# A change to a kernel

A Trainium2 kernel in raw Bass. Each change is traced through the code before it is run; then its result is given, and at the end why.

## The inputs

From the reference program:

~~~python
kernel_name = 'mk_recurrent_d2_jaxref_r8_9d55b3'
~~~

The reference program's inputs, by name, type and shape:

~~~text
L0_attn_x: float32 [1, 2048, 128]
L0_attn_W: float32 [256, 128]
L0_ffn_conv_w: float32 [128, 128, 3]
L0_ffn_conv_b: float32 [128]
L0_ffn_wqkv: float32 [384, 128]
L0_ffn_bqkv: float32 [384]
L0_ffn_wo: float32 [128, 128]
L0_ffn_bo: float32 [128]
L0_ffn_ln1_g: float32 [128]
L0_ffn_ln1_b: float32 [128]
L0_ffn_gate_w: float32 [128, 8]
L0_ffn_gate_b: float32 [8]
L0_ffn_w1: float32 [8, 128, 512]
L0_ffn_b1: float32 [8, 512]
L0_ffn_w2: float32 [8, 512, 128]
L0_ffn_b2: float32 [8, 128]
L0_ffn_ln2_g: float32 [128]
L0_ffn_ln2_b: float32 [128]
L1_attn_w_norm: float32 [128]
L1_attn_W_in: float32 [512, 128]
L1_attn_W_dt: float32 [256, 256]
L1_attn_b_dt: float32 [256]
L1_attn_W_out: float32 [128, 256]
L1_ffn_Wr: float32 [128, 16]
L1_ffn_br: float32 [16]
L1_ffn_W1: float32 [16, 128, 512]
L1_ffn_W3: float32 [16, 128, 512]
L1_ffn_W2: float32 [16, 512, 128]
L1_ffn_gamma: float32 [16, 128]
L1_ffn_beta: float32 [16, 128]
~~~

## The kernel

This version passes the check below. Parts that the changes do not touch are left out, as marked.

~~~python
from contextlib import ExitStack
import concourse.bass as bass
from concourse import mybir
ALU = mybir.AluOpType
ACT = mybir.ActivationFunctionType
AX = mybir.AxisListType
F32 = mybir.dt.float32
BF16 = mybir.dt.bfloat16
U32 = mybir.dt.uint32
P = 128
N = 2048
T = N // P
CH = 512
C = N // CH
TC = CH // P
EPS = 1e-5
H = 16
DH = P // H
PARTS = 3
# ... lines 20 to 24 left out
VROW = DH + 1
VW = 32
QUADS = P // VW
BLOCKS = C * H
STEPS = TC * BLOCKS
LEAD = 8
SLOTS = 3
EARLY = 3
# ... lines 33 to 41 stand in the diff
for _name, _w in (("ident", P), ("conv", 3 * P), ("qkv", 3 * P), ("gru", 2 * P),
                  ("wo", P), ("gate", E0), ("wr", E1), ("win", 2 * INNER), ("wdt", 2 * INNER),
# ... lines 44 to 48 left out
COLS = {}
_at = 0
for _name, _w in (("conv_b", 1), ("bq", 1), ("bk", 1), ("b1", E0 * FT), ("b_dt", 2), ("w_norm", 1),
                  ("ln1_g", 1), ("ln1_b", 1), ("token", T), ("spare", NT), ("bo", 1)):
    COLS[_name] = (_at, _at + _w)
    _at += _w
COLS_W = _at
# ... lines 56 to 62 stand in the diff
W_ALL = 3 * F1
PICK = 32
class Chain:
    def __init__(self, eng, sem):
        self.eng, self.sem, self.base, self.n = eng, sem, 0, 0
    def did(self, ins):
        ins.then_inc(self.sem, 1)
        self.n += 1
    def settle(self):
        self.eng.wait_ge(self.sem, self.base + self.n)
    def step(self, ins):
        self.did(ins)
        self.settle()
    def total(self):
        return self.base + self.n
    def at(self, count):
        self.base, self.n = count, 0
class Order:
    def __init__(self, *steps):
        self.at = {step: i + 1 for i, step in enumerate(steps)}
        self.total = len(steps)
    def n(self, step, c):
        return self.at[step, c]
class Steps:
    def __init__(self, **steps):
        self.banks, self.before, at = steps, {}, 0
        for name, n in steps.items():
            self.before[name] = at
            at += n
        self.total = at
    def n(self, step, c=None):
        return self.before[step] + (self.banks[step] if c is None else c + 1)
def bank_of(n):
    return (n - 1) % 8
def build(nc, x, mats, cols, rows, b2, gains, pick, tri, ones, w1, w2, w_all, out):
    with ExitStack() as ctx:
        def sb(name, shape, dt=F32):
            return ctx.enter_context(nc.sbuf_tensor(name, shape, dt))
# ... lines 101 to 108 stand in the diff
        big = sb("big", [P, E1 * W_ALL])
        q_all = big[:, 0:H * N // 2].bitcast(BF16).rearrange("p (h n) -> p h n", h=H)
        k_all = big[:, H * N // 2:H * N // 2 + H * KEYS // 2].bitcast(BF16).rearrange("p (h n) -> p h n", h=H)
# ... lines 112 to 116 left out
        late = sb("late", [P, N])
        gate_c = late
        ones_row = sb("ones_row", [1, P])
        v_cols = sb("v_cols", [P, T * H * VROW + VW])
        V = v_cols[:, 0:T * H * VROW].rearrange("p (t h w) -> p t h w", t=T, h=H)
        o_sum = sb("o_sum", [P, 2, CH])
# ... lines 123 to 125 left out
        col_sb = sb("col_sb", [P, COLS_W])
# ... lines 127 to 141 left out
        m_turned = sb("m_turned", [P, 2, VW], BF16)
        zeros = sb("zeros", [P, TC])
# ... lines 144 to 150 stand in the diff
        gate_p = sb("gate_p", [P, T, E0])
        gate_rest = sb("gate_rest", [P, T, E0])
# ... lines 153 to 158 left out
        xn2 = xn
# ... lines 160 to 163 left out
        lam = [tmpT, ctx_sb[:, :, :].rearrange("p t d -> p (t d)")]
        z_tmp = [w1_buf[:, 0, :], w1_buf[:, 1, :], w2_buf[:, 0, :], w2_buf[:, 1, :]]
# ... lines 166 to 171 left out
        rp, place = (route[:, i * T * E1:(i + 1) * T * E1].rearrange("p (t e) -> p t e", t=T) for i in range(2))
        tot, upto = (route[:, i * T * E1:(i + 1) * T * E1].rearrange("p (e t) -> p e t", t=T) for i in range(2, 4))
# ... lines 174 to 179 stand in the diff
        hot_w = late[:, N // 2:N // 2 + T * 2 * E1].rearrange("p (t e) -> p t e", t=T)
        hot_wT = ctx_sb[0:2 * E1, :, :].rearrange("p t d -> p (t d)")
# ... lines 182 to 184 left out
        end = sb("end", [P, E1])
        pos = sb("pos", [P, 2, T])
# ... lines 187 to 209 stand in the diff
        m_dram = nc.dram_tensor("m_dram", [BLOCKS, P, VW], BF16, kind="Internal").ap()
        o_dram = nc.dram_tensor("o_dram", [C, P, H, CH], F32, kind="Internal").ap()
# ... lines 212 to 214 left out
        def col(name, i=0):
            return col_sb[:, COLS[name][0] + i:COLS[name][0] + i + 1]
        def row(name):
            return row_sb[:, ROWS[name][0]:ROWS[name][1]]
        ident = mat("ident")
# ... lines 220 to 224 left out
        cols_in = sem("cols_in")
        rows_in = sem("rows_in")
        consts_set = sem("consts_set")
        dve_chain = sem("dve_chain")
        pool_chain = sem("pool_chain")
# ... lines 230 to 257 left out
        pv_done = sem("pv_done")
# ... lines 259 to 282 left out
        h_dve = sem("h_dve")
        p_mm = sem("p_mm")
# ... lines 285 to 291 stand in the diff
        rms_inv = sem("rms_inv")
        h_norm = sem("h_norm")
        h_norm_pool = sem("h_norm_pool")
        route_exp = sem("route_exp")
        mask_set = sem("mask_set")
# ... lines 297 to 308 stand in the diff
        g_mm = sem("g_mm")
        g_act = sem("g_act")
        g_dve = sem("g_dve")
        gt_mm = sem("gt_mm")
        gt_act = sem("gt_act")
        yt_mm = sem("yt_mm")
        yt_dve = sem("yt_dve")
# ... lines 316 to 323 stand in the diff
        hot_act = sem("hot_act")
        shift_mm = sem("shift_mm")
# ... lines 326 to 343 left out
        POST_MM = Steps(O=C, Y=C, G=1, p=C, s=2)
        P_BANKS, S_BANKS = (1, 2, 3, 7), (6, 0)
        POST_ACT = Steps(Y=C, p=C, s=2)
# ... lines 347 to 355 stand in the diff
            return b // H, b % H
        def key_tile(s, r):
# ... lines 358 to 371 left out
        def load_chunk(eng, qc, p):
            a = (0, 0, 0, 1, 1, 1, 2)[p]
            at = slice(qc * CH, (qc + 1) * CH)
            for g in range(2):
                rows_of = slice(g * GROUP + p * DH, g * GROUP + (p + 1) * DH)
                eng.dma_start(q_all[rows_of, :, at], parts_dram[0, a, :, at].rearrange("(h d) n -> d h n", h=H))\
                    .then_inc(chunk_in, 16)
# ... lines 379 to 385 stand in the diff
            for c in range(C):
                sp.dma_start(x_sb[:, c * TC:(c + 1) * TC, :], xv[:, c * TC:(c + 1) * TC, :]).then_inc(x_in[c], 16)
# ... lines 388 to 396 left out
            sp.wait_ge(proj_act, PROJ.n("K", C - 1))
# ... lines 398 to 463 left out
            for k in range(4):
                w = E1 * W_ALL // 4
                sp.dma_start(big[:, k * w:(k + 1) * w], w_all[:, k * w:(k + 1) * w]).then_inc(wall_in, 16)
            for e in range(2, E0, 2):
                for par in range(2):
                    sp.wait_ge(h_mm, C * FT * (e + par - 1))
# ... lines 470 to 491 stand in the diff
            for c in range(C):
                for k, y in enumerate((y1, y2)):
                    at = k * N + c * CH
                    sp.dma_start(y[:, c * TC:(c + 1) * TC, :],
                                 yt_dram[at:at + CH, :].rearrange("(t p) d -> p t d", p=P)).then_inc(rows_back[c], 16)
# ... lines 497 to 502 left out
        def _(pool):
            ch = Chain(pool, pool_chain)
            nc.gpsimd.memset(xnT[:, 0:1], 0.0).then_inc(edges_set, 1)
            pool.wait_ge(edges_set, 1)
            nc.gpsimd.memset(xnT[:, N + 1:N + 2], 0.0).then_inc(edges_set, 1)
# ... lines 508 to 512 left out
            ch.step(nc.gpsimd.memset(v_cols[:, T * H * VROW:T * H * VROW + VW], 0.0))
            nc.gpsimd.memset(ones_row[:, :], 1.0).then_inc(consts_set, 1)
# ... lines 515 to 532 stand in the diff
                ch.step(nc.gpsimd.tensor_tensor(sT[:, at], sT[:, at], sig_h[:, at], ALU.add))
                nc.gpsimd.tensor_tensor(sT[:, at], sT[:, at], gate_z[:, at], ALU.mult).then_inc(gru_mix, 1)
            def split_maxima(b):
# ... lines 536 to 547 left out
                nc.gpsimd.tensor_tensor(m_cols[:, 2 * TC:3 * TC], m_rest[:, :], zeros[:, :], ALU.add).then_inc(mp_ready, 1)
# ... lines 549 to 558 left out
            def scale_sum(qc):
                at = slice(qc * CH, (qc + 1) * CH)
                pool.wait_ge(inv_back, 16 * (qc + 1))
                nc.gpsimd.tensor_tensor(ctxT[:, at], ctxT[:, at], o_inv, ALU.mult).then_inc(ctx_ready, 1)
# ... lines 563 to 567 left out
            for b in range(BLOCKS):
# ... lines 569 to 580 left out
                if b > H and b % H == 12:
# ... lines 582 to 612 stand in the diff
            act.dma_start(mat_sb[:, P:MATS_1], mats[:, P:MATS_1]).then_inc(mats_in, 16)
            act.dma_start(col_sb[:, :], cols[:, :]).then_inc(cols_in, 16)
# ... lines 615 to 621 left out
            nc.scalar.copy(ident_bf[:, :], ident).then_inc(identb_set, 1)
            def copy_turned(c):
# ... lines 624 to 627 left out
                nc.scalar.copy(xnT[:, 1 + c * CH:1 + (c + 1) * CH], PS[:, bank_of(n), :]).then_inc(proj_act, 1)
# ... lines 629 to 774 left out
            for c in range(C):
                act.wait_ge(second_mm, SECOND_MM.n("B", c))
                nc.scalar.activation(hT[:, c * CH:(c + 1) * CH], PS[:, bank_of(SECOND_MM.n("B", c)), :], ACT.Copy,
                                     scale=col("w_norm")).then_inc(second_act, 1)
            for j in range(2):
                for c in range(C):
                    n = SECOND_MM.n("UW"[j], c)
                    act.wait_ge(second_mm, n)
                    nc.scalar.activation(u[j][:, c * CH:(c + 1) * CH], PS[:, bank_of(n), :], ACT.Silu)\
                        .then_inc(second_act, 1)
            for j in range(2):
                for c in range(C):
                    n = SECOND_MM.n("M", j * C + c)
                    act.wait_ge(second_mm, n)
                    if j:
                        act.wait_ge(te_set, 1)
                    nc.scalar.activation(lam[j][:, c * CH:(c + 1) * CH], PS[:, bank_of(n), :], ACT.Sigmoid,
                                         bias=col("b_dt", j)).then_inc(second_act, 1)
            act.wait_ge(pos_set, 1)
            act.wait_ge(hot_w_set, 2)
            for j in range(2):
                for c in range(C):
# ... lines 797 to 845 stand in the diff
            act.wait_ge(yt_mm, NT)
            act.wait_ge(g_mm, NT)
            for c in range(C):
                act.wait_ge(shift_mm, c + 1)
                nc.scalar.copy(chunk_shift(c), PS[:, C + c, :].rearrange("p (t d) -> p t d", t=TC)).then_inc(shift_act, 1)
# ... lines 851 to 855 left out
        def _(dve):
# ... lines 857 to 1031 left out
            v.tensor_tensor(rp[:, :, :], PS[:, bank_of(SECOND_MM.n("L")), 0:T * E1].rearrange("p (t e) -> p t e", e=E1),
                            row("br").unsqueeze(1).broadcast_to([P, T, E1]), ALU.add).then_inc(second_dve, 1)
# ... lines 1034 to 1052 left out
                ch.did(v.tensor_tensor(hot[:, k, :, :], row("iota")[:, 0:E1].unsqueeze(1).broadcast_to([P, T, E1]),
                                       over_e(top_f[:, k, :]), ALU.is_equal))
# ... lines 1055 to 1063 left out
            ch.step(v.tensor_scalar(te_thr[:, :], row("iota")[:, 0:T], float(P), None, ALU.mult))
# ... lines 1065 to 1075 left out
            v.tensor_tensor(place[:, :, :], upto[:, :, :].rearrange("p e t -> p t e"), kb[:, 0, :, :],
                            ALU.add).then_inc(second_dve, 1)
            dve.wait_ge(second_dve, SECOND_DVE.n("K"))
# ... lines 1079 to 1108 stand in the diff
                v.tensor_tensor(chunk(s1, c), PS[:, bank_of(n), :].rearrange("p (t d) -> p t d", t=TC),
# ... lines 1110 to 1177 stand in the diff
                dve.wait_ge(shift_act, c + 1)
                g1, g2 = (PS[:, 2 * c:2 * c + 2, :].rearrange("p b (i w) -> p (b i) w", i=2)[:, :, i * P:(i + 1) * P]
# ... lines 1180 to 1184 left out
                v.tensor_tensor(chunk(y1, c), chunk(y1, c), chunk_shift(c), ALU.add).then_inc(mixed, 1)
            for c in range(C):
                dve.wait_ge(silu1, c + 1)
                ch.step(v.tensor_tensor(chunk(y1, c), chunk(y1, c), chunk(s1, c), ALU.mult))
                v.tensor_tensor(chunk(x_sb, c), chunk(x_sb, c), chunk(y1, c), ALU.add).then_inc(done, 1)
        @block.tensor
        def _(pe):
            pe.wait_ge(ident_in, 16)
            def transposes(c):
                def mms(bank):
                    for i in range(TC):
                        pe.wait_ge(xn_ready, c * TC + i + 1)
                        last = pe.transpose(bank[:, i * P:(i + 1) * P], xn[:, c * TC + i, :], ident)
                    return last
                return mms
            def conv(c):
                def mms(bank):
                    pe.wait_ge(proj_act, PROJ.n("T", min(c + 1, C - 1)))
                    for k in range(3):
                        last = pe.matmul(bank, mat("conv")[:, k * P:(k + 1) * P], xnT[:, c * CH + k:c * CH + k + CH],
# ... lines 1205 to 1210 left out
            def values(c):
                def mms(bank):
                    pe.matmul(bank, ones_row[:, :], row("bv")[0:1, :], start=True, stop=False)
                    for i in range(TC):
                        t = c * TC + i
                        last = pe.matmul(bank[:, i * P:(i + 1) * P], xcT[:, t * P:(t + 1) * P],
# ... lines 1217 to 1219 left out
            def first(step, c, mms):
# ... lines 1221 to 1319 left out
            def fill(step, c, mms):
                mms(PS[:, bank_of(POST_MM.n(step, c)), :]).then_inc(post_mm, 1)
# ... lines 1322 to 1346 left out
                fill("Y", c, turn_tiles(lambda i: x1[:, c * TC + i, :]))
# ... lines 1348 to 1376 left out
            def fill(step, c, mms):
                mms(PS[:, bank_of(SUM_MM.n(step, c)), :]).then_inc(sum_mm, 1)
            def turn_sum(c):
                pe.wait_ge(r_dve, c + 1)
                fill("R", c, turn_tiles(lambda i: ctxT[:, (c * TC + i) * P:(c * TC + i + 1) * P]))
# ... lines 1382 to 1396 left out
            for c in range(C):
                def mms(bank):
                    for i in range(TC):
                        last = pe.transpose(bank[0:E0, i * P:(i + 1) * P], gate_p[:, c * TC + i, :], ident)
# ... lines 1401 to 1404 left out
            for c in range(2):
                def mms(bank):
                    for i in range(2 * TC):
                        last = pe.transpose(bank[0:PARTS * PICK, i * P // 2:(i + 1) * P // 2].bitcast(BF16),
# ... lines 1409 to 1423 left out
                fill("S", c, turn_tiles(lambda i: sT[:, (c * TC + i) * P:(c * TC + i + 1) * P]))
            def fill(step, c, mms):
                mms(PS[:, bank_of(SECOND_MM.n(step, c)), :]).then_inc(second_mm, 1)
            pe.wait_ge(sum_act, C)
            pe.wait_ge(sum_dve, C)
            def logits(c):
                pe.wait_ge(second_act, SECOND_ACT.n("A", c))
                for t in range(c * TC, (c + 1) * TC):
                    last = pe.matmul(PS[:, bank_of(SECOND_MM.n("L")), t * E1:(t + 1) * E1], xn2T[:, t * P:(t + 1) * P],
# ... lines 1433 to 1436 left out
                fill("A", c, turn_tiles(lambda i: xn2[:, c * TC + i, :]))
# ... lines 1438 to 1445 left out
                fill("B", c, turn_tiles(lambda i: hN[:, c * TC + i, :]))
            def from_h(part, c):
                return lambda bank: pe.matmul(bank, mat("win")[:, part * P:(part + 1) * P],
                                              hT[:, c * CH:(c + 1) * CH], start=True, stop=True)
# ... lines 1450 to 1460 left out
            for c in range(C):
                if c == C - 1:
                    pe.wait_ge(second_act, SECOND_ACT.n("U", 0))
                fill("W", c, from_h(1, c))
            for j in range(2):
                for c in range(C):
                    def mms(bank):
                        for i in range(2):
                            at = (i * 2 + j) * P
                            last = pe.matmul(bank, mat("wdt")[:, at:at + P], u[i][:, c * CH:(c + 1) * CH],
# ... lines 1471 to 1473 left out
                    if j == 0:
                        pe.wait_ge(second_act, SECOND_ACT.n("W", c))
# ... lines 1476 to 1485 stand in the diff
                        at = slice((c * TC + i) * P, (c * TC + i + 1) * P)
                        for j in range(2):
# ... lines 1488 to 1552 stand in the diff
            pe.wait_ge(g_dve, NT)
            for c in range(C):
                for i in range(TC):
                    mm = pe.transpose(PS[0:2 * E1, c, i * P:(i + 1) * P], hot_w[:, c * TC + i, :], ident)
                mm.then_inc(hot_mm, 1)
            pe.wait_ge(yt_dve, NT)
            pe.wait_ge(xt_act, NT)
            for c in range(C):
                pe.wait_ge(hot_act, c + 1)
                for i in range(TC):
                    at = slice((c * TC + i) * P, (c * TC + i + 1) * P)
                    mm = pe.matmul(PS[:, C + c, i * P:(i + 1) * P], hot_wT[:, at], gains_sb[:, 2 * P:3 * P],
                                   start=True, stop=True)
                mm.then_inc(shift_mm, 1)
# ... lines 1567 to 1572 left out
def kernel(**inputs):
# ... lines 1574 to 1588 left out
    cols = {"conv_b": g["L0_ffn_conv_b"][:, None], "bq": bqkv[0][:, None], "bk": bqkv[1][:, None],
# ... lines 1590 to 1592 left out
            "token": np.arange(N, dtype=np.float32).reshape(T, P).T,
# ... lines 1594 to 1600 stand in the diff
    w_all = np.concatenate([g["L1_ffn_W1"], g["L1_ffn_W3"], tiles(g["L1_ffn_W2"])], axis=2)
    pick = np.zeros((PARTS, PICK, E0, P), np.uint16)
# ... lines 1603 to 1627 left out
~~~

## The check

Each version is built for the chip and then run in the instruction-level simulator with its race detector on. The run must end, and the outputs must be finite and agree with the reference within bounds. A version can fail by a data race, a semaphore race, a deadlock, NaN or inf, wrong values, a read of memory that it has not written, or a refusal by the build. The simulator fills memory that was never written with NaN and refuses most reads of bytes that still belong to an earlier tile.

## Change 1, to the kernel above

~~~diff
--- before.py
+++ after.py
@@ -33,9 +33,10 @@
 E0, F0 = 8, 512
 E1, F1 = 16, 512
 FT = F0 // P
-LOOP = 8
-NT = LOOP * -(-((2 * N + (P - 1) * E1) // P) // LOOP)
-ROW_W = P + 2
+NT = 16 * -(-((2 * N + (P - 1) * E1) // P) // 16)
+GROUPS = [*(range(i, i + 4) for i in range(0, NT - 4, 4)), range(NT - 4, NT - 2), range(NT - 2, NT - 1),
+          range(NT - 1, NT)]
+XT, RING = 4, 16
 INNER = 2 * P
 MATS = {}
 _at = 0
@@ -56,7 +57,7 @@
 ROWS = {}
 _at = 0
 for _name, _w in (("bv", CH), ("ln2_g", P), ("ln2_b", P),
-                  ("gate_b", E0), ("br", E1), ("iota", NT)):
+                  ("gate_b", E0), ("br", E1), ("iota", P)):
     ROWS[_name] = (_at, _at + _w)
     _at += _w
 ROWS_W = _at
@@ -101,8 +102,7 @@
         def sem(name):
             return ctx.enter_context(nc.semaphore(name))
         x_sb = sb("x_sb", [P, T, P])
-        xn_rows = sb("xn_rows", [P, T, ROW_W])
-        xn = xn_rows[:, :, 0:P]
+        xn = sb("xn", [P, T, P])
         xnT = sb("xnT", [P, N + 2])
         sT = sb("sT", [P, N])
         xcT = sb("xcT", [P, N])
@@ -144,7 +144,7 @@
         den = sb("den", [P, QUADS, CH // 8])
         probs = [ctx_sb[:, :, :].rearrange("p t d -> p (t d)").rearrange("p (s q) -> p s q", s=TC),
                  xnT[:, 0:N].rearrange("p (s q) -> p s q", s=TC),
-                 xn_rows[:, :, :].rearrange("p t d -> p (t d)")[:, 0:N].rearrange("p (s q) -> p s q", s=TC)]
+                 xn[:, :, :].rearrange("p t d -> p (t d)").rearrange("p (s q) -> p s q", s=TC)]
         ctxT = tmpT
         x1 = xn
         x1T = xnT[:, 0:N]
@@ -174,6 +174,15 @@
         rs = sb("rs", [P, T])
         top = sb("top", [P, T, 8])
         top_i = sb("top_i", [P, T, 8], U32)
+        near_i, far_i = (gate_rest[:, :, :].rearrange("p t e -> p (t e)")[:, i * 2 * T:(i + 1) * 2 * T].bitcast(U32)
+                         .rearrange("p (k t) -> p k t", k=2) for i in range(2))
+        slots = den[:, :, :].rearrange("p a q -> p (a q)")
+        found, slot_f = slots[:, 0:2 * NT], slots[:, 2 * NT:3 * NT]
+        near, far = (slots[:, at:at + 2 * T].rearrange("p (k t) -> p k t", k=2) for at in (3 * NT, 3 * NT + 2 * T))
+        in_tile = v_cols[:, 0:T * P].bitcast(BF16).rearrange("p (k t r) -> p k t r", k=2, t=T)
+        of_tile = [a.bitcast(BF16).rearrange("p (t n) -> p t n", t=T) for a in (
+            late[:, 0:T * NT], o_sum[:, :, :].rearrange("p a q -> p (a q)")[:, 0:T * NT])]
+        dest, token = (gate_p[:, :, :].rearrange("p t e -> p (t e)")[:, i * NT:(i + 1) * NT].bitcast(U32) for i in range(2))
         top_f = sb("top_f", [P, 2, T])
         wgt = sb("wgt", [P, 2, T])
         hot = w2_buf[:, 0, :].rearrange("p (k t e) -> p k t e", k=2, t=T)
@@ -187,23 +196,18 @@
         pos_i = sb("pos_i", [P, 2, T], U32)
         te_thr = sb("te_thr", [P, T])
         te = sb("te", [P, NT])
-        other = sb("other", [P, 4])
-        dest_f = sb("dest_f", [P, NT])
-        dest = sb("dest", [P, LOOP], U32)
         te_i = sb("te_i", [1, NT], U32)
         te_cmp = hN[:, 0:NT * E1 // P, :].rearrange("p a b -> p (a b)").rearrange("p (t e) -> p t e", e=E1)
-        xt = late[:, 0:4 * ROW_W].rearrange("p (s w) -> p s w", s=4)
+        xt = late[:, 0:XT * P].rearrange("p (s w) -> p s w", s=XT)
         xtT = w1_buf[:, 1, :].rearrange("p (s d) -> p s d", s=4)
         hid = v_cols[:, 0:2 * CH].rearrange("p (s f) -> p s f", s=2)
         hidT = w2_buf
-        y_ring = xnT[:, 0:LOOP * P].rearrange("p (s d) -> p s d", s=LOOP)
-        y_mom = sb("y_mom", [P, LOOP, 2])
-        y_st = sb("y_st", [P, LOOP, 6])
-        y_rstd = sb("y_rstd", [P, LOOP])
-        FILL = NT // 4
+        y_ring = xnT[:, 0:RING * P].rearrange("p (s d) -> p s d", s=RING)
+        y_mom = sb("y_mom", [P, RING, 2])
+        y_st = sb("y_st", [P, RING, 6])
+        y_rstd = sb("y_rstd", [P, RING])
         spare = col_sb[:, COLS["spare"][0]:COLS["spare"][1]]
-        empty = v_cols[:, 0:FILL * ROW_W].rearrange("p (n w) -> p n w", w=ROW_W)
-        xg_dram = nc.dram_tensor("xg_dram", [NT * P, ROW_W], F32, kind="Internal").ap()
+        xn_dram = nc.dram_tensor("xn_dram", [N, P], F32, kind="Internal").ap()
         yt_dram = nc.dram_tensor("yt_dram", [3 * N + NT * P, P], F32, kind="Internal").ap()
         PS = ctx.enter_context(nc.psum_tensor("PS", [P, 8, CH], F32))
         parts_dram = nc.dram_tensor("parts_dram", [2, PARTS, P, N], BF16, kind="Internal").ap()
@@ -285,7 +289,12 @@
         y_mm = sem("y_mm")
         r_dve = sem("r_dve")
         wall_in = sem("wall_in")
-        zero_out = sem("zero_out")
+        xn_out = sem("xn_out")
+        far_set = sem("far_set")
+        number_set = sem("number_set")
+        in_tile_set = sem("in_tile_set")
+        of_tile_set = sem("of_tile_set")
+        token_set = sem("token_set")
         norm3 = sem("norm3")
         rms_sum = sem("rms_sum")
         rms_root = sem("rms_root")
@@ -297,12 +306,13 @@
         pos_set = sem("pos_set")
         hot_w_set = sem("hot_w_set")
         te_set = sem("te_set")
-        scattered = sem("scattered")
         second_mm = sem("second_mm")
         second_act = sem("second_act")
         second_dve = sem("second_dve")
-        z_used = sem("z_used")
+        z0_used = sem("z0_used")
+        z1_used = sem("z1_used")
         s_gated = sem("s_gated")
+        lam_scan = sem("lam_scan")
         xt_in = [sem(f"xt_in{i}") for i in range(4)]
         xt_mm = sem("xt_mm")
         xt_act = sem("xt_act")
@@ -316,8 +326,6 @@
         y_var = sem("y_var")
         y_std = sem("y_std")
         y_norm = sem("y_norm")
-        other_set = sem("other_set")
-        dest_set = sem("dest_set")
         y_out = sem("y_out")
         rows_back = [sem(f"rows_back{c}") for c in range(C)]
         hot_mm = sem("hot_mm")
@@ -347,9 +355,9 @@
         POST_DVE = Steps(O=C, G=1)
         HB, PB = 4, 6
         SUM_MM = Steps(R=C, S=C)
-        SECOND_MM = Steps(A=C, L=1, B=C, U=C, K=1, W=C, M=2 * C, Z=2 * C, Y=C)
+        SECOND_MM = Steps(A=C, L=1, B=C, U=C, K=1, W=C, M=2 * C, R=1, Z=2 * C, Y=C)
         SECOND_ACT = Steps(A=C, B=C, U=C, W=C, M=2 * C, Z=2 * C)
-        SECOND_DVE = Steps(L=1, K=1, Y=C)
+        SECOND_DVE = Steps(L=1, K=1, R=1, Y=C)
         H1B, H3B, GB, XB, YB = 0, 2, 4, 5, 6
         SB, MB, PVB = 0, SLOTS, SLOTS + 4
         def block_of(b):
@@ -379,7 +387,8 @@
         def chunk_shift(c):
             return big[:, c * CH:(c + 1) * CH].rearrange("p (t d) -> p t d", t=TC)
         def z_memory_free(eng):
-            eng.wait_ge(z_used, 2 * C)
+            eng.wait_ge(z0_used, C)
+            eng.wait_ge(z1_used, C)
         @block.sync
         def _(sp):
             xv = x.rearrange("(t p) d -> p t d", p=P)
@@ -470,22 +479,10 @@
                     sp.dma_start(w1_buf[:, par, :], w1[e + par]).then_inc(w1_in[par], 16)
                     sp.wait_ge(y_mm, C * FT * (e + par - 1))
                     sp.dma_start(w2_buf[:, par, :], w2[e + par]).then_inc(w2_in[par], 16)
-            sp.wait_ge(scattered, 16 * 2 * T)
-            def load_tile(n, k):
-                sp.dma_start(xt[:, k, :], xg_dram[bass.ds(n * P, P), :]).then_inc(xt_in[k], 16)
-            for k in range(4):
-                load_tile(k, k)
-            for k in range(4):
-                sp.wait_ge(xt_mm, k + 1)
-                sp.wait_ge(dest_set, k + 1)
-                load_tile(4 + k, k)
-            with sp.Fori(1, NT // LOOP) as b:
-                for half in range(2):
-                    for k in range(4):
-                        n = LOOP * b + 4 * half + k
-                        sp.wait_ge(xt_mm, n - 3)
-                        sp.wait_ge(dest_set, n - 3)
-                        load_tile(n, k)
+            for c in range(C):
+                sp.wait_ge(norm3, (c + 1) * TC)
+                sp.dma_start(xn_dram.rearrange("(t p) d -> p t d", p=P)[:, c * TC:(c + 1) * TC, :],
+                             xn2[:, c * TC:(c + 1) * TC, :]).then_inc(xn_out, 16)
             z_memory_free(sp)
             sp.wait_ge(s_gated, C)
             sp.wait_ge(y_out, 16 * NT)
@@ -515,18 +512,6 @@
             pool.wait_ge(consts_set, 2)
             ch.step(nc.gpsimd.memset(reset[:, :, :], 1.0))
             ch.step(nc.gpsimd.memset(reset[:, :, 0:1], 0.0))
-            def clear_slots():
-                pool.wait_ge(pv_done, STEPS)
-                ch.step(nc.gpsimd.memset(empty[:, :, :], 0.0))
-                pool.wait_ge(cols_in, 16)
-                ch.step(nc.gpsimd.memset(empty[:, :, P + 1:P + 2], -1.0))
-                for k in range(NT // FILL):
-                    if k > 0:
-                        pool.wait_ge(zero_out, 16 * k)
-                    ch.step(nc.gpsimd.tensor_copy(empty[:, :, P:P + 1],
-                                                  spare[:, k * FILL:(k + 1) * FILL].unsqueeze(2)))
-                    pool.dma_start(xg_dram.rearrange("(n p) d -> p n d", p=P)[:, k * FILL:(k + 1) * FILL, :],
-                                   empty[:, :, :]).then_inc(zero_out, 16)
             def mix_gates(c):
                 at = slice(c * CH, (c + 1) * CH)
                 pool.wait_ge(gates_set, 2 * (c + 1))
@@ -582,31 +567,40 @@
                     scale_sum(b // H - 1)
             sum_quads(C - 1)
             scale_sum(C - 1)
-            clear_slots()
-            pool_total = ch.total()
             pool.wait_ge(rms_inv, 1)
             pool.wait_ge(norm3, T)
             for t in range(T // 2, T):
                 nc.gpsimd.tensor_scalar(hN[:, t, :], xn2[:, t, :], rms[:, t:t + 1], None, ALU.mult)\
                     .then_inc(h_norm_pool, 1)
-            pool.wait_ge(zero_out, 16 * (NT // FILL))
-            pool.wait_ge(pos_set, 1)
-            for t in range(T):
-                for k in range(2):
-                    pool.indirect_dma_start(xg_dram[:, :], bass.IndirectOffsetOnAxis(ap=pos_i[:, k, t:t + 1], axis=0),
-                                            xn_rows[:, t, :], None).then_inc(scattered, 16)
-            def scatter_outputs(b, half):
-                pool.wait_ge(y_norm, b + 1)
-                ch.did(pool.nop())
-                for k in range(4 * half, 4 * half + 4):
-                    pool.indirect_dma_start(yt_dram[:, :], bass.IndirectOffsetOnAxis(ap=dest[:, k:k + 1], axis=0),
-                                            y_ring[:, k, :], None).then_inc(y_out, 16)
-            scatter_outputs(0, 0)
-            scatter_outputs(1, 1)
-            with pool.Fori(1, NT // LOOP) as b:
-                for half in range(2):
-                    scatter_outputs(2 * b + half, half)
-            pool.wait_ge(pool_chain, pool_total + NT // 4)
+            for k in range(2):
+                pool.wait_ge(far_set, k + 1)
+                nc.gpsimd.tensor_tensor(of_tile[k][:, :, 0:NT], of_tile[k][:, :, NT:2 * NT],
+                                        row("iota")[:, k * T + 1:(k + 1) * T + 1].unsqueeze(2).broadcast_to([P, T, NT]),
+                                        ALU.mult).then_inc(number_set, 1)
+            pool.wait_ge(lam_scan, 1)
+            for c in range(C):
+                pool.wait_ge(second_act, SECOND_ACT.n("Z", c))
+                nc.gpsimd.tensor_tensor(lam[0][:, c * CH:(c + 1) * CH], lam[0][:, c * CH:(c + 1) * CH], z_tmp[c],
+                                        ALU.mult).then_inc(z0_used, 1)
+            def gather_slots(n):
+                if n >= XT:
+                    pool.wait_ge(xt_mm, n - XT + 1)
+                pool.indirect_dma_start(xt[:, n % XT, :], None, xn_dram[:, :],
+                                        bass.IndirectOffsetOnAxis(ap=token[:, n:n + 1], axis=0))\
+                    .then_inc(xt_in[n % XT], 16)
+            def scatter_outputs(i):
+                pool.wait_ge(y_norm, i + 1)
+                for n in GROUPS[i]:
+                    pool.indirect_dma_start(yt_dram[:, :], bass.IndirectOffsetOnAxis(ap=dest[:, n:n + 1], axis=0),
+                                            y_ring[:, n % RING, :], None).then_inc(y_out, 16)
+            pool.wait_ge(xn_out, 16 * C)
+            pool.wait_ge(token_set, 1)
+            for n in range(NT):
+                gather_slots(n)
+                if n >= 15 and n % 4 == 3:
+                    scatter_outputs((n - 15) // 4)
+            for i in range((NT - 12) // 4, len(GROUPS)):
+                scatter_outputs(i)
         @block.scalar
         def _(act):
             act.dma_start(ident, mats[:, 0:P]).then_inc(ident_in, 16)
@@ -797,49 +791,40 @@
                     n = SECOND_MM.n("Z", j * C + c)
                     act.wait_ge(second_mm, n)
                     if j:
-                        act.wait_ge(z_used, c + 1)
+                        act.wait_ge(z0_used, c + 1)
                     nc.scalar.activation(z_tmp[c], PS[:, bank_of(n), :], ACT.Silu).then_inc(second_act, 1)
-            def copy_slots(n, k):
+            def copy_slots(n):
                 act.wait_ge(xt_mm, n + 1)
-                if not (isinstance(n, int) and n < 4):
+                if n >= XT:
                     act.wait_ge(g_mm, n - 3)
-                nc.scalar.copy(xtT[:, k % 4, :], PS[:, XB, 0:P]).then_inc(xt_act, 1)
-            def gate_slots(n, k):
+                nc.scalar.copy(xtT[:, n % 4, :], PS[:, XB, 0:P]).then_inc(xt_act, 1)
+            def gate_slots(n):
                 act.wait_ge(g_mm, n + 1)
-                if not (isinstance(n, int) and n < 2):
+                if n >= 2:
                     act.wait_ge(gt_mm, n - 1)
-                nc.scalar.activation(hid[:, k % 2, :], PS[:, H1B + k % 2, :], ACT.Silu).then_inc(g_act, 1)
-            def copy_hidden(n, k):
+                nc.scalar.activation(hid[:, n % 2, :], PS[:, H1B + n % 2, :], ACT.Silu).then_inc(g_act, 1)
+            def copy_hidden(n):
                 act.wait_ge(gt_mm, n + 1)
-                if not (isinstance(n, int) and n < 2):
+                if n >= 2:
                     act.wait_ge(yt_mm, n - 1)
-                nc.scalar.copy(hidT[:, k % 2, :], PS[:, GB, :]).then_inc(gt_act, 1)
-            def roots(b, half):
-                act.wait_ge(y_var, b + 1)
-                at = slice(4 * half, 4 * half + 4)
+                nc.scalar.copy(hidT[:, n % 2, :], PS[:, GB, :]).then_inc(gt_act, 1)
+            def roots(i):
+                act.wait_ge(y_var, i + 1)
+                at = slice(GROUPS[i][0] % RING, GROUPS[i][-1] % RING + 1)
                 nc.scalar.activation(y_rstd[:, at], y_rstd[:, at], ACT.Sqrt).then_inc(y_std, 1)
-            def experts_act(b, first, last):
-                for k in range(LOOP):
-                    n = LOOP * b + k
-                    if not (last and k == LOOP - 1):
-                        gate_slots(n + 1, k + 1)
-                    copy_hidden(n, k)
-                    if not (last and k >= LOOP - 3):
-                        copy_slots(n + 3, k + 3)
-                    if k == 1 and not first:
-                        roots(2 * b - 1, 1)
-                    if k == 5:
-                        roots(2 * b, 0)
             z_memory_free(act)
-            copy_slots(0, 0)
-            copy_slots(1, 1)
-            copy_slots(2, 2)
-            gate_slots(0, 0)
-            experts_act(0, True, False)
-            with act.Fori(1, NT // LOOP - 1) as b:
-                experts_act(b, False, False)
-            experts_act(NT // LOOP - 1, False, True)
-            roots(NT // 4 - 1, 1)
+            for n in range(3):
+                copy_slots(n)
+            gate_slots(0)
+            for n in range(NT):
+                if n + 1 < NT:
+                    gate_slots(n + 1)
+                copy_hidden(n)
+                if n + 3 < NT:
+                    copy_slots(n + 3)
+                for i, group in enumerate(GROUPS):
+                    if n == min(max(group[-1] + 2, NT - 2 if group[-1] >= NT - 6 else 0), NT - 1):
+                        roots(i)
             for c in range(C):
                 act.wait_ge(hot_mm, c + 1)
                 nc.scalar.copy(hot_wT[:, c * CH:(c + 1) * CH], PS[0:2 * E1, c, :]).then_inc(hot_act, 1)
@@ -1079,30 +1064,59 @@
             for k in range(2):
                 ch.step(v.tensor_tensor(rp[:, :, :], hot[:, k, :, :], place[:, :, :], ALU.mult))
                 ch.step(v.tensor_reduce(pos[:, k, :], rp[:, :, :], AX.X, ALU.add))
-            dve.wait_ge(cols_in, 16)
-            ch.did(v.tensor_copy(xn_rows[:, :, P:P + 1], col_sb[:, COLS["token"][0]:COLS["token"][1]].unsqueeze(2)))
-            ch.did(v.tensor_copy(xn_rows[:, :, P + 1:P + 2], top_f[:, 0, :].unsqueeze(2)))
+            v.tensor_copy(pos_i[:, :, :], pos[:, :, :]).then_inc(pos_set, 1)
+            dve.wait_ge(pos_set, 1)
+            ch.did(v.tensor_scalar(near_i[:, :, :], pos_i[:, :, :], P - 1, None, ALU.bitwise_and))
+            ch.did(v.tensor_scalar(far_i[:, :, :], pos_i[:, :, :], 7, None, ALU.logical_shift_right))
             ch.settle()
-            v.tensor_copy(pos_i[:, :, :], pos[:, :, :]).then_inc(pos_set, 1)
+            ch.did(v.tensor_copy(far[:, :, :], far_i[:, :, :]))
+            ch.did(v.tensor_copy(near[:, :, :], near_i[:, :, :]))
+            ch.settle()
+            for k in range(2):
+                v.tensor_tensor(of_tile[k][:, :, NT:2 * NT], row("iota")[:, 0:NT].unsqueeze(1).broadcast_to([P, T, NT]),
+                                far[:, k, :].unsqueeze(2).broadcast_to([P, T, NT]), ALU.is_equal).then_inc(far_set, 1)
+            for k in range(2):
+                v.tensor_tensor(in_tile[:, k, :, :], row("iota").unsqueeze(1).broadcast_to([P, T, P]),
+                                near[:, k, :].unsqueeze(2).broadcast_to([P, T, P]), ALU.is_equal).then_inc(in_tile_set, 1)
+                dve.wait_ge(number_set, k + 1)
+                v.tensor_scalar(of_tile[k][:, :, NT:2 * NT], of_tile[k][:, :, NT:2 * NT], col("token"), None, ALU.mult)\
+                    .then_inc(of_tile_set, 1)
             for k in range(2):
                 v.tensor_tensor(hot_w[:, :, k * E1:(k + 1) * E1], hot[:, k, :, :], over_e(wgt[:, k, :]), ALU.mult)\
                     .then_inc(hot_w_set, 1)
             dve.wait_ge(second_act, SECOND_ACT.n("B"))
             dve.wait_ge(second_mm, SECOND_MM.n("B"))
-            ch.step(v.tensor_tensor(te_cmp, row("iota").unsqueeze(2).broadcast_to([P, NT, E1]),
+            ch.step(v.tensor_tensor(te_cmp, row("iota")[:, 0:NT].unsqueeze(2).broadcast_to([P, NT, E1]),
                                     end[:, :].unsqueeze(1).broadcast_to([P, NT, E1]), ALU.is_ge))
             ch.step(v.tensor_reduce(te[:, :], te_cmp, AX.X, ALU.add))
             ch.step(v.tensor_scalar(te[:, :], te[:, :], float(E1 - 1), None, ALU.min))
             v.tensor_copy(te_i[:, :], te[0:1, :]).then_inc(te_set, 1)
-            dve.wait_ge(second_act, SECOND_ACT.n("M"))
-            for j in range(2):
+            def recur(j):
+                dve.wait_ge(second_mm, SECOND_MM.n("M"))
+                dve.wait_ge(second_act, SECOND_ACT.n("M", j * C + C - 1))
                 ch.step(v.scalar_tensor_tensor(u[j][:, :], lam[j][:, :], 1.0, u[j][:, :], ALU.subtract, ALU.mult))
-                ch.step(v.tensor_tensor_scan(lam[j][:, :], lam[j][:, :], u[j][:, :], 0.0, ALU.mult, ALU.subtract))
-            for j in range(2):
-                for c in range(C):
-                    dve.wait_ge(second_act, SECOND_ACT.n("Z", j * C + c))
-                    v.tensor_tensor(lam[j][:, c * CH:(c + 1) * CH], lam[j][:, c * CH:(c + 1) * CH], z_tmp[c],
-                                    ALU.mult).then_inc(z_used, 1)
+                v.tensor_tensor_scan(lam[j][:, :], lam[j][:, :], u[j][:, :], 0.0, ALU.mult, ALU.subtract)\
+                    .then_inc(lam_scan, 1)
+            def place_tokens():
+                n = SECOND_MM.n("R")
+                dve.wait_ge(second_mm, n)
+                v.tensor_copy(found[:, :], PS[:, bank_of(n), 0:2 * NT]).then_inc(second_dve, 1)
+                dve.wait_ge(second_dve, SECOND_DVE.n("R"))
+                ch.step(v.scalar_tensor_tensor(slot_f[:, :], found[:, 0:NT], float(P), found[:, NT:2 * NT],
+                                               ALU.mult, ALU.add))
+                ch.step(v.scalar_tensor_tensor(slot_f[:, :], slot_f[:, :], float(P), spare, ALU.subtract, ALU.subtract))
+                ch.step(v.scalar_tensor_tensor(slot_f[:, :], found[:, 0:NT], 1.0, slot_f[:, :], ALU.min, ALU.mult))
+                ch.step(v.tensor_tensor(slot_f[:, :], slot_f[:, :], spare, ALU.add))
+                ch.step(v.tensor_copy(dest[:, :], slot_f[:, :]))
+                v.tensor_scalar(token[:, :], dest[:, :], N - 1, None, ALU.bitwise_and).then_inc(token_set, 1)
+            recur(0)
+            place_tokens()
+            recur(1)
+            dve.wait_ge(lam_scan, 2)
+            for c in range(C):
+                dve.wait_ge(second_act, SECOND_ACT.n("Z", C + c))
+                v.tensor_tensor(lam[1][:, c * CH:(c + 1) * CH], lam[1][:, c * CH:(c + 1) * CH], z_tmp[c],
+                                ALU.mult).then_inc(z1_used, 1)
             for c in range(C):
                 n = SECOND_MM.n("Y", c)
                 dve.wait_ge(second_mm, n)
@@ -1110,68 +1124,48 @@
                                 chunk(xn2, c), ALU.add).then_inc(second_dve, 1)
             dve.wait_ge(second_dve, SECOND_DVE.n("Y"))
             dve.nop().then_inc(s_gated, C)
-            def multiply(n, k):
+            def multiply(n):
                 dve.wait_ge(g_act, n + 1)
-                v.tensor_tensor(hid[:, k % 2, :], hid[:, k % 2, :], PS[:, H3B + k % 2, :], ALU.mult).then_inc(g_dve, 1)
-            def find_rows(n, k, loads):
-                dve.wait_ge(xt_in[k % 4], 16 * loads)
-                v.tensor_scalar(other[:, k % 4:k % 4 + 1], xt[:, k % 4, P + 1:P + 2], te[:, bass.ds(n, 1)], float(N),
-                                ALU.not_equal, ALU.mult).then_inc(other_set, 1)
-                dve.wait_ge(other_set, n + 1)
-                v.tensor_tensor(dest_f[:, bass.ds(n, 1)], xt[:, k % 4, P:P + 1], other[:, k % 4:k % 4 + 1], ALU.add)\
-                    .then_inc(dest_set, 1)
-            def take_output(n, k):
+                v.tensor_tensor(hid[:, n % 2, :], hid[:, n % 2, :], PS[:, H3B + n % 2, :], ALU.mult).then_inc(g_dve, 1)
+            def take_output(n):
+                r = n % RING
                 dve.wait_ge(yt_mm, n + 1)
-                if k % 4 == 0 and not (isinstance(n, int) and n < LOOP):
-                    dve.wait_ge(y_out, 16 * n - 64)
-                v.tensor_copy(y_ring[:, k, :], PS[:, YB + k % 2, 0:P]).then_inc(yt_dve, 1)
+                if n >= RING:
+                    dve.wait_ge(y_out, 16 * (n - RING + 1))
+                v.tensor_copy(y_ring[:, r, :], PS[:, YB + n % 2, 0:P]).then_inc(yt_dve, 1)
                 dve.wait_ge(yt_dve, n + 1)
-                ch.step(v.bn_stats(y_st[:, k, :], y_ring[:, k, :]))
-                ch.did(dve.nop())
-                ch.step(v.bn_aggr(y_mom[:, k, :], y_st[:, k, :]))
-                if k % 4 == 3:
-                    v.tensor_scalar(y_rstd[:, k - 3:k + 1], y_mom[:, k - 3:k + 1, 1], EPS, None, ALU.add)\
-                        .then_inc(y_var, 1)
-            def finish_outputs(b, half):
-                dve.wait_ge(dest_set, 4 * b + 4)
-                dve.wait_ge(y_std, b + 1)
-                at = slice(4 * half, 4 * half + 4)
-                ch.did(v.reciprocal(y_rstd[:, at], y_rstd[:, at]))
-                ch.did(v.tensor_copy(dest[:, at], dest_f[:, bass.ds(4 * b, 4)]))
+                ch.step(v.bn_stats(y_st[:, r, :], y_ring[:, r, :]))
+                ch.step(v.bn_aggr(y_mom[:, r, :], y_st[:, r, :]))
+                for group in GROUPS:
+                    if n == group[-1]:
+                        at = slice(group[0] % RING, r + 1)
+                        v.tensor_scalar(y_rstd[:, at], y_mom[:, at, 1], EPS, None, ALU.add).then_inc(y_var, 1)
+            def finish_outputs(i):
+                dve.wait_ge(y_std, i + 1)
+                at = slice(GROUPS[i][0] % RING, GROUPS[i][-1] % RING + 1)
+                ch.step(v.reciprocal(y_rstd[:, at], y_rstd[:, at]))
+                for n in GROUPS[i]:
+                    r = n % RING
+                    last = v.tensor_scalar(y_ring[:, r, :], y_ring[:, r, :], y_mom[:, r, 0:1], y_rstd[:, r:r + 1],
+                                           ALU.subtract, ALU.mult)
+                    if n < GROUPS[i][-1]:
+                        ch.did(last)
                 ch.settle()
-                for k in range(4 * half, 4 * half + 4):
-                    ch.did(v.tensor_scalar(y_ring[:, k, :], y_ring[:, k, :], y_mom[:, k, 0:1], y_rstd[:, k:k + 1],
-                                           ALU.subtract, ALU.mult))
-                ch.settle()
-                dve.nop().then_inc(y_norm, 1)
-            def experts_dve(b, first, last):
-                for k in range(LOOP):
-                    n = LOOP * b + k
-                    if not (last and k == LOOP - 1):
-                        multiply(n + 1, k + 1)
-                    if not (first and k == 0):
-                        take_output(n - 1, (k - 1) % LOOP)
-                    if not (last and k >= LOOP - 3):
-                        find_rows(n + 3, k + 3, 2 * b + 1 + (k + 3) // 4)
-                    if k == 2 and not first:
-                        finish_outputs(2 * b - 1, 1)
-                    if k == 6:
-                        finish_outputs(2 * b, 0)
+                last.then_inc(y_norm, 1)
             dve.wait_ge(te_set, 1)
-            for k in range(3):
-                find_rows(k, k, 1)
-            multiply(0, 0)
-            experts_dve(0, True, False)
-            per = LOOP * 3 + 2 * (2 + 4)
-            start = ch.total()
-            with dve.Fori(1, NT // LOOP - 1) as b:
-                ch.at(start + (b - 1) * per)
-                experts_dve(b, False, False)
-                assert ch.n == per, ch.n
-            ch.at(start + (NT // LOOP - 2) * per)
-            experts_dve(NT // LOOP - 1, False, True)
-            take_output(NT - 1, LOOP - 1)
-            finish_outputs(NT // 4 - 1, 1)
+            multiply(0)
+            for n in range(NT):
+                if n + 1 < NT:
+                    multiply(n + 1)
+                if n > 0:
+                    take_output(n - 1)
+                for i, group in enumerate(GROUPS):
+                    if n == group[-1] + 3 and i < len(GROUPS) - 4:
+                        finish_outputs(i)
+            finish_outputs(len(GROUPS) - 4)
+            take_output(NT - 1)
+            for i in range(len(GROUPS) - 3, len(GROUPS)):
+                finish_outputs(i)
             for c in range(C):
                 dve.wait_ge(rows_back[c], 16 * 2)
                 dve.wait_ge(gain_mm, (c + 1) * TC)
@@ -1476,10 +1470,23 @@
                     if i == C - 1:
                         pe.wait_ge(second_dve, SECOND_DVE.n("K"))
                     fill("M", i, mms)
+            def find_slots(bank):
+                for k in range(2):
+                    pe.wait_ge(in_tile_set, k + 1)
+                    pe.wait_ge(of_tile_set, k + 1)
+                    for t in range(T):
+                        last = pe.matmul(bank[:, 0:2 * NT], in_tile[:, k, t, :], of_tile[k][:, t, :],
+                                         start=(k == 0 and t == 0), stop=(k == 1 and t == T - 1))
+                return last
+            pe.wait_ge(second_act, SECOND_ACT.n("M", 0))
+            fill("R", 0, find_slots)
             for j in range(2):
                 for c in range(C):
-                    pe.wait_ge(second_act, SECOND_ACT.n("M", j * C + c))
-                    fill("Z", j * C + c, from_h(2 + j, c))
+                    i = j * C + c
+                    pe.wait_ge(second_act, SECOND_ACT.n("M", min(i + 1, 2 * C - 1)))
+                    if i == 2 * C - 1:
+                        pe.wait_ge(second_dve, SECOND_DVE.n("R"))
+                    fill("Z", i, from_h(2 + j, c))
             for c in range(C):
                 def mms(bank):
                     for i in range(TC):
@@ -1488,65 +1495,59 @@
                             last = pe.matmul(bank[:, i * P:(i + 1) * P], lam[j][:, at],
                                              mat("wout")[:, j * P:(j + 1) * P], start=(j == 0), stop=(j == 1))
                     return last
-                pe.wait_ge(z_used, C + c + 1)
+                pe.wait_ge(z0_used, c + 1)
+                pe.wait_ge(z1_used, c + 1)
                 pe.wait_ge(second_act, SECOND_ACT.n("Z", c))
                 fill("Y", c, mms)
             def expert(n):
                 return pe.value_load(te_i[0:1, bass.ds(n, 1)], min_val=0, max_val=E1 - 1)
-            def turn_slots(n, k, loads):
-                pe.wait_ge(xt_in[k % 4], 16 * loads)
-                if not (isinstance(n, int) and n == 0):
+            def turn_slots(n):
+                pe.wait_ge(xt_in[n % XT], 16 * (n // XT + 1))
+                if n > 0:
                     pe.wait_ge(xt_act, n)
-                pe.transpose(PS[:, XB, 0:P], xt[:, k % 4, 0:P], ident).then_inc(xt_mm, 1)
-            def hidden_slots(n, k):
+                pe.transpose(PS[:, XB, 0:P], xt[:, n % XT, :], ident).then_inc(xt_mm, 1)
+            def hidden_slots(n):
                 e = expert(n)
                 pe.wait_ge(xt_act, n + 1)
-                if not (isinstance(n, int) and n < 2):
+                if n >= 2:
                     pe.wait_ge(g_dve, n - 1)
                 for b, w in ((H1B, 0), (H3B, F1)):
-                    mm = pe.matmul(PS[:, b + k % 2, :], xtT[:, k % 4, :], big[:, bass.ds(e * W_ALL + w, F1)],
+                    mm = pe.matmul(PS[:, b + n % 2, :], xtT[:, n % 4, :], big[:, bass.ds(e * W_ALL + w, F1)],
                                    start=True, stop=True)
                 mm.then_inc(g_mm, 1)
-            def turn_hidden(n, k):
+            def turn_hidden(n):
                 pe.wait_ge(g_dve, n + 1)
-                if not (isinstance(n, int) and n == 0):
+                if n > 0:
                     pe.wait_ge(gt_act, n)
                 for f in range(F1 // P):
-                    mm = pe.transpose(PS[:, GB, f * P:(f + 1) * P], hid[:, k % 2, f * P:(f + 1) * P], ident)
+                    mm = pe.transpose(PS[:, GB, f * P:(f + 1) * P], hid[:, n % 2, f * P:(f + 1) * P], ident)
                 mm.then_inc(gt_mm, 1)
-            def outputs(n, k):
+            def outputs(n):
                 e = expert(n)
                 pe.wait_ge(gt_act, n + 1)
-                if not (isinstance(n, int) and n < 2):
+                if n >= 2:
                     pe.wait_ge(yt_dve, n - 1)
                 for f in range(F1 // P):
-                    mm = pe.matmul(PS[:, YB + k % 2, 0:P], hidT[:, k % 2, f * P:(f + 1) * P],
+                    mm = pe.matmul(PS[:, YB + n % 2, 0:P], hidT[:, n % 2, f * P:(f + 1) * P],
                                    big[:, bass.ds(e * W_ALL + 2 * F1 + f * P, P)],
                                    start=(f == 0), stop=(f == F1 // P - 1))
                 mm.then_inc(yt_mm, 1)
-            def experts_pe(b, first, last):
-                for k in range(LOOP):
-                    n = LOOP * b + k
-                    if not (last and k == LOOP - 1):
-                        hidden_slots(n + 1, k + 1)
-                    if not (first and k == 0):
-                        outputs(n - 1, k + 1)
-                    turn_hidden(n, k)
-                    if not (last and k >= LOOP - 3):
-                        turn_slots(n + 3, k + 3, 2 * b + 1 + (k + 3) // 4)
             pe.wait_ge(second_act, SECOND_ACT.total)
             pe.wait_ge(second_dve, SECOND_DVE.total)
             pe.wait_ge(te_set, 1)
             pe.wait_ge(wall_in, 64)
-            turn_slots(0, 0, 1)
-            turn_slots(1, 1, 1)
-            turn_slots(2, 2, 1)
-            hidden_slots(0, 0)
-            experts_pe(0, True, False)
-            with pe.Fori(1, NT // LOOP - 1) as b:
-                experts_pe(b, False, False)
-            experts_pe(NT // LOOP - 1, False, True)
-            outputs(NT - 1, 1)
+            for n in range(3):
+                turn_slots(n)
+            hidden_slots(0)
+            for n in range(NT):
+                if n + 1 < NT:
+                    hidden_slots(n + 1)
+                if n > 0:
+                    outputs(n - 1)
+                turn_hidden(n)
+                if n + 3 < NT:
+                    turn_slots(n + 3)
+            outputs(NT - 1)
             pe.wait_ge(hot_w_set, 2)
             pe.wait_ge(gt_act, NT)
             pe.wait_ge(g_act, NT)
@@ -1594,7 +1595,7 @@
             "spare": (2 * N + np.arange(NT * P, dtype=np.float32)).reshape(NT, P).T}
     rows = {"bv": np.tile(bqkv[2], TC),
             "ln2_g": g["L0_ffn_ln2_g"], "ln2_b": g["L0_ffn_ln2_b"], "gate_b": g["L0_ffn_gate_b"],
-            "br": g["L1_ffn_br"], "iota": np.arange(NT, dtype=np.float32)}
+            "br": g["L1_ffn_br"], "iota": np.arange(P, dtype=np.float32)}
     gamma, beta = g["L1_ffn_gamma"], g["L1_ffn_beta"]
     gains = np.zeros((2, E1, 3, P), np.float32)
     gains[0, :, 0], gains[1, :, 1], gains[0, :, 2], gains[1, :, 2] = gamma, gamma, beta, beta
~~~

### Trace

1. The hunks, in order.
   - Constants: NT is rewritten; GROUPS, XT=4 and RING=16 are added; ROW_W and LOOP go. `iota` grows from 48 to 128 columns.
   - `xn` loses its two extra columns, and `probs[2]` follows.
   - New views: near_i/far_i in `gate_rest`, found/slot_f/near/far in `den`, in_tile in `v_cols`, of_tile in `late` and `o_sum`, dest/token in `gate_p`. `y_ring` has 16 slots.
   - `xg_dram` becomes `xn_dram`. Semaphores xn_out, far_set, number_set, in_tile_set, of_tile_set, token_set, z0_used, z1_used and lam_scan are added.
   - SECOND_MM and SECOND_DVE gain step R.
   - SP writes `xn_dram`. Pool loses the clearing and the row scatter, and gains number products, z products and gathers.
   - ACT, DVE and PE expert loops are unrolled; DVE gains `place_tokens`, PE gains `find_slots`.

2. Sizes. 2N+127*16 = 6128, and 6128//128 = 47, so NT = 48. GROUPS holds eleven groups of four (0-3 to 40-43), then 44-45, 46 and 47: 14 groups. `den` has 4*64 = 256 columns; the views end at 3*48+64 = 208. `gate_p` has 128, used 96. `gate_rest` has 128, used 64. in_tile is 4096 bf16 in 2048 words; of_tile is 16*96 = 1536 bf16 in 768 words, inside late's 2048 and o_sum's 1024. `y_ring` takes 2048 of xnT's 2050. All fit.

3. Do the values come out right? `of_tile[k]` second half is `far == n`. Pool multiplies it by iota[kT+1 .. kT+T] into the first half; DVE then scales the second by `col("token")`, whose column 0 is the partition p. The product sums at most one hit per slot: found = kT+t+1 and p, or zeros. The slot value is (kT+t+1)*128+p-128 = kN+token. For an empty slot, min(0,1) gives 0 and `spare` is added. token = dest & 2047 is always a row of `xn_dram`. Values up to 127 are exact in bf16. The arithmetic closes.

4. Order around of_tile: does DVE overwrite what Pool still reads? `dve.wait_ge(number_set, k + 1)` stands before the scaling, and Pool waits `far_set, k + 1`. PE waits both `in_tile_set` and `of_tile_set`. The later overwrites (`xt` over late, `hid` over v_cols) follow token_set and PE's own expert stage, both after R. Closed.

5. PSUM banks. M are numbers 19-26 (banks 2..7,0,1), R is 27 (bank 2), Z 28-35 (banks 3,4,5,6,7,0,1,2), Y 36-39 (banks 3-6). R waits ACT's M 0. Z i waits M i+1, which used the same bank; Z 7 shares bank 2 with R and waits `second_dve` R. Y c waits Z c. DVE increments L, K, R, Y in the order of SECOND_DVE. Closed.

6. Z and lam. Pool waits lam_scan 1 and Z c before the j=0 product; ACT waits `z0_used, c + 1` before refilling `z_tmp[c]`; PE's Y waits both z0_used and z1_used. DVE waits lam_scan 2 before its own products. The `cols_in` waits that went: `col_sb` is already read by ACT's bias operands whose results DVE consumes. Closed on the printed lines.

7. Gathers. The four `xn_out` DMAs share one semaphore, but Pool waits the whole 64. Slot n%4 has its own `xt_in`; gather n waits `xt_mm` n-3, so transpose n-4 has already seen the former load. One DMA per semaphore is in flight. Closed.

8. Deadlock in the unrolled loops? roots(i) at ACT trip last+2 comes after gate_slots(last+3), so DVE's multiply(last+2) can pass and take_output(last) can run. At the end, roots 10 falls at trip 46 and 11-13 at 47; DVE finishes group 10 after take_output(46), then takes 47, then finishes 11-13. Pool scatters group i after gather 15+4i, and the remainder 9..13 afterwards. No cycle appears.

9. finish_outputs attaches y_norm to the last normalisation, with no nop after the settle. The PSUM page of the Trainium skill calls VectorE's queue strict FIFO. Every counted wait here takes DVE completions in that order too, so this does not stand out as a failure.

10. The ring's reuse. take_output now has
    `if n >= RING: dve.wait_ge(y_out, 16 * (n - RING + 1))`.
    Which DMAs can supply that count? For n=16 the wait is 16, meant for scatter 0. DVE reaches it in trip 17. finish_outputs(i) runs at trip 4i+6, so groups 0, 1 and 2 (trips 6, 10, 14) have given y_norm. Multiply(18) has also passed, so PE's transposes through 19 are done and xt_mm is at least 20. Pool may therefore have issued gather 23 and scatter_outputs(2): twelve scatters on one semaphore. Scatter 0 shares its group with 1-3, issued back to back with no wait on a completion between them.

11. Does the wait prove scatter 0 landed? The DMA page of the Trainium skill says each of the engines posts its own increment, and that with two DMAs in flight on one semaphore a count meant for the first can be filled by the later one's early completions. It also says that same-queue DMAs are not ordered. So by the page's warning alone 16 can be met by parts of scatters 0-3 while scatter 0 still reads `y_ring[:, 0, :]`, which tensor_copy then overwrites.

12. Does another line close it? The former code waited only at k%4==0 for 16n-64: at n=8 that is 64, with only group 0 released by DVE (group 1 was finished at trip 10, after take_output(8)). At n=12 it is 128, with eight released. That count was the full total issued. Now at n=16 the total may be 192 against a wait of 16, and at n=47 the wait is 512 with up to 44 scatters (704) released. Pool has no wait on y_out between scatters. Nothing printed closes it through `y_out` itself.

13. Space: the `xn` tail and three small tiles shed 368 bytes, while iota and the y tiles add 608, about 240 net; the total cannot be formed. Many unrolled `value_load` calls depend on the builder's register handling, which no printed line settles.

14. Weighing: slot placement, banks and loop order hold. The y_out wait is a partial count on a semaphore shared by several unordered scatters, first met at n=16. It would be reported as a wait that different increments can meet; the data race on y_ring is its consequence. The doubt is whether the check models Pool's scatters as finishing in order. The forecast is a semaphore race.

Verdict before the run: it fails with a semaphore race (chance of passing: 36 in 100).

### Result

The version passed the check.

## Why change 1 passed

A near version failed with a data race:

~~~text
RaceCondition: Single-core race (core 0)
WRITE(xnT) without proper synchronization with prior op READ(xnT) that updates y_out to 656, but this WRITE only waited on y_out >= 512. The prior op is SDMA packets on SWDGE queue 0 (qPoolDynamic) engines 0,1,2,3,4,5,6,7,8,9,10,11,12,13,14,15 (#220 on engine 0).
Prior Instruction I-2438 :  PL DMACopy out=[dt.float32@yt_dram_set:[[128, 12288], [1, 128]]] in=[dt.float32@xnT_set+1024:[[2050, 128], [1, 128]], dt.uint32@gate_p_set+40:[[128, 128], [1, 1]], R[Pool_last_index_2436]] queue=qPoolDynamic mode=Copy oob_is_err=True cce_op=AluOpType.bypass single_packet=False ant_dge_precooked=False  update:S[y_out]+=16
[cut]
~~~

From that version to this one:

~~~diff
--- before.py
+++ after.py
@@ -1161,8 +1161,9 @@
                     take_output(n - 1)
                 for i, group in enumerate(GROUPS):
-                    if n == group[-1] + 3 and group[-1] < NT - 4:
+                    if n == group[-1] + 3 and i < len(GROUPS) - 4:
                         finish_outputs(i)
+            finish_outputs(len(GROUPS) - 4)
             take_output(NT - 1)
-            for i in range(len(GROUPS) - 4, len(GROUPS)):
+            for i in range(len(GROUPS) - 3, len(GROUPS)):
                 finish_outputs(i)
             for c in range(C):
~~~

The easiest place to break was the in-place rewrite of `y_ring` in `finish_outputs`, because Pool scatters from those slots once `y_norm` is raised. A group must be normalised exactly once.

In this version `i < len(GROUPS) - 4` finishes groups 0 to 9 in the loop. Group 10 (tiles 40-43) follows through `finish_outputs(len(GROUPS) - 4)`, and groups 11 to 13 through `range(len(GROUPS) - 3, len(GROUPS))`.

The near version had `group[-1] < NT - 4`. Since 43 < 44, group 10 was finished at trip 46 and again by `range(len(GROUPS) - 4, len(GROUPS))`. The message fits: `gate_p_set+40` and 656 = 16*41 name scatter 40, and `xnT_set+1024` is slot 8. DVE's largest wait on `y_out` is 16*(47-16+1) = 512, in `take_output(47)`. The writer is not named, but the only printed write to `y_ring` slot 8 after that wait is the second normalisation of tile 40.

The refill stands behind `dve.wait_ge(y_out, 16 * (n - RING + 1))` and, ahead of it, `dve.wait_ge(yt_mm, n + 1)`. The message compares the total an operation reaches with the value waited for; what covers scatter 0 (total 16) is likely the gathers: Pool issues gathers 16-19 behind scatters 0-3 on the same queue, and PE waited for gather 19's full `xt_in` count before the matmul that `yt_mm` 17 counts. The run shows that the checker accepts this wait here; it shows nothing about a chip.

The trace in hindsight. Steps 12 and 14 went wrong as a forecast. The counts in steps 10 to 12 are right, but "Nothing printed closes it" looked only at `y_out` and left out the gathers, which Pool issues behind the scatters on the same queue and which PE waits for at their full `xt_in` counts. Step 14 doubted only whether the check models Pool's scatters as finishing in order, and still forecast a semaphore race.

The code before the run bore on this: each `xt_in` is waited at its full total, and from gather 16 on the gathers that raise it stand behind scatters on Pool's queue. The message later showed cumulative totals being compared; an increment that the wait did not count is safe when it is ordered after the wait or after the increments that the wait counted; scatters 1-3 here are neither. By the DMA page, 16 increments may come from several scatters across engines, so the count 16 by itself does not show slot 0 free (a chip was not run).

Step 8 placed group 10 correctly, "DVE finishes group 10 after take_output(46), then takes 47", but tested only for a cycle. It never checked that each group is finished once, which is where the near version failed. Step 13's doubt about `value_load` did not materialise in the build.

To carry over. When a software-pipelined loop is unrolled with uneven tail groups, list which group indices the in-loop condition and the tail range each cover, and check that every in-place finish runs once. Before calling a partial-count wait on several in-flight DMAs open, list the later DMAs of the same queue that are waited at full count.
